# A change to a kernel

A Trainium2 kernel in Tile for eight cores. Each change is traced through the code before it is run; then its result is given, and at the end why.

## The inputs

From the reference program:

~~~python
kernel_name = 'mk_rec_standalone_d1_rec_r8_756f7b'
_drawn_inputs = setup_float32
def setup_float32(seed: int=0):
    np.random.seed(seed)
    _w = jnp.asarray
    def _rec_inputs():
        import jax
        import jax.numpy as jnp
        _rk = jax.random.key(0)
        r_x = -7.10856e-05 + 0.999911 * jax.random.normal(jax.random.fold_in(_rk, 1), (512, 512, 64), jnp.float32)
        return r_x
    r_x = _rec_inputs()
    def _L0_rec_setup():
        import jax, jax.numpy as jnp
        import numpy as np
        B, DIM, C = (256, 512, 64)
        INTER = DIM // 4
        EPS = 1e-05
        key = jax.random.key(0)
        ks = jax.random.split(key, 14)
        def n(k, shape, scale=0.05):
            return jax.random.normal(k, shape, dtype=jnp.float32) * scale
        return {'x': jax.random.normal(ks[0], (B, DIM, C), dtype=jnp.float32), 'W1': n(ks[1], (C, INTER, DIM)), 'b1': n(ks[2], (C, INTER)), 'g1': 1.0 + n(ks[3], (C, INTER)), 'be1': n(ks[4], (C, INTER)), 'm1': n(ks[5], (C, INTER)), 'v1': jax.random.uniform(ks[6], (C, INTER), dtype=jnp.float32, minval=0.5, maxval=1.5), 'W2': n(ks[7], (C, DIM, INTER)), 'b2': n(ks[8], (C, DIM)), 'g2': 1.0 + n(ks[9], (C, DIM)), 'be2': n(ks[10], (C, DIM)), 'm2': n(ks[11], (C, DIM)), 'v2': jax.random.uniform(ks[12], (C, DIM), dtype=jnp.float32, minval=0.5, maxval=1.5)}
    _L0_rec_all = _L0_rec_setup()
    _L0_rec_in = {k: v for k, v in _L0_rec_all.items() if k in ('W1', 'b1', 'g1', 'be1', 'm1', 'v1', 'W2', 'b2', 'g2', 'be2', 'm2', 'v2')}
    del _L0_rec_all
    return {'r_x': r_x, 'L0_rec_W1': _L0_rec_in['W1'], 'L0_rec_b1': _L0_rec_in['b1'], 'L0_rec_g1': _L0_rec_in['g1'], 'L0_rec_be1': _L0_rec_in['be1'], 'L0_rec_m1': _L0_rec_in['m1'], 'L0_rec_v1': _L0_rec_in['v1'], 'L0_rec_W2': _L0_rec_in['W2'], 'L0_rec_b2': _L0_rec_in['b2'], 'L0_rec_g2': _L0_rec_in['g2'], 'L0_rec_be2': _L0_rec_in['be2'], 'L0_rec_m2': _L0_rec_in['m2'], 'L0_rec_v2': _L0_rec_in['v2']}
def setup_float32(seed=0):
    import zlib
    import numpy as np
    out = dict(_drawn_inputs(seed))
    spreads = {}
    factors = {'L0_rec_b1': 5.659,
     'L0_rec_g1': 4.965,
     'L0_rec_be1': 5.899,
     'L0_rec_m1': 5.697,
     'L0_rec_g2': 200.0,
     'L0_rec_be2': 24.268,
     'L0_rec_v2': 21.836}
    for name, (base, spread) in spreads.items():
        noise = np.random.default_rng([zlib.crc32(name.encode()), seed]).standard_normal(out[name].shape)
        drawn = base * np.exp(spread * noise) if base else spread * noise
        out[name] = jnp.asarray(drawn.astype(out[name].dtype))
    for name, factor in factors.items():
        out[name] = (out[name] * factor).astype(out[name].dtype)
    return out
def setup_inputs():
    return {k: jnp.asarray(v).astype(jnp.bfloat16) for k, v in setup_float32(0).items()}
~~~

## The kernel

This version passes the check below.

~~~python
from contextlib import ExitStack
from concourse import bass, mybir
from concourse.kernels.custom_comms.operand import get_peer_info
from concourse.libnrt import ArmIdentity
from concourse.masks import make_identity
BF = mybir.dt.bfloat16
F32 = mybir.dt.float32
ACT = mybir.ActivationFunctionType
ALU = mybir.AluOpType
EPS = 1e-5
AXES = ("core_a", "core_b", "hbm")
def input_shard_spec():
    spec = {"r_x": (None, None, AXES)}
    for n in ("b1", "g1", "be1", "m1", "v1", "b2", "g2", "be2", "m2", "v2"):
        spec["L0_rec_" + n] = (AXES, None)
    return spec
def kernel(tc, ins, outs):
    nc = tc.nc
    ET = mybir.EngineType
    x = ins["r_x"]
    p = {k[len("L0_rec_"):]: v for k, v in ins.items() if k != "r_x"}
    out = outs[0]
    NC = 8
    NJ = 4
    NQ = 4
    NSLOT = 5
    NCH = NJ * NQ
    cuts = {0: (16, 16, 16, 16, 16, 16, 32), 1: (32, 32, 32, 32)}
    pieces = [(k, sum(cuts.get(k, (64, 64))[:i]), n) for k in range(NCH) for i, n in enumerate(cuts.get(k, (64, 64)))]
    arms = [ArmIdentity(k, n=128) for k in range(128)]
    by_logical = {a.logical: a for a in arms}
    def credit_table():
        rows = []
        for a in arms:
            row, used = [], 0
            if a.logical % 8 == 0:
                for r in (4, 5, 6, 7, 1, 2, 3):
                    to = by_logical[a.logical + r]
                    free = get_peer_info(a.pa, to.pa).peer_dma_mask & ~used
                    bit = free & -free
                    used |= bit
                    row.append((int(to), bit.bit_length() - 1))
            rows.append(tuple(row))
        return tuple(rows)
    table = credit_table()
    with ExitStack() as es:
        const = es.enter_context(tc.tile_pool(name="const", bufs=1))
        raw = es.enter_context(tc.tile_pool(name="raw", bufs=3))
        work = es.enter_context(tc.tile_pool(name="work", bufs=2))
        ypool = es.enter_context(tc.tile_pool(name="ypool", bufs=2 * NJ))
        tp = es.enter_context(tc.psum_pool(name="tp", bufs=3))
        hp = es.enter_context(tc.psum_pool(name="hp", bufs=2))
        yp = es.enter_context(tc.psum_pool(name="yp", bufs=3))
        recv = [const.tile([128, 7, 128, 8], BF, name=f"recv{s}") for s in range(NSLOT)]
        xn = [raw.tile([128, 512, NC], BF, name="x0", tag="raw")]
        W1n = raw.tile([128, NC, 512], BF, name="W1n", tag="raw")
        W2n = const.tile([128, NQ, 4, 2, 128], BF, name="W2n")
        W2r = const.tile([128, 3, 4, 2, 128], BF, name="W2r")
        relay = const.tile([128, 4, 2, 128], BF, name="relay")
        relay1 = const.tile([64, 256], BF, name="relay1")
        obuf = [const.tile([128, 64, 64], BF, name=f"o{i}") for i in range(4)]
        W1r = obuf[3][:, 0:16, :].rearrange("p d c -> p (d c)").rearrange("p (c d) -> p c d", c=2)
        W2r0 = obuf[3][:, 16:32, :].rearrange("p d c -> p (d c)").rearrange("p (c e i) -> p c e i", c=4, e=2)
        relay2 = obuf[2][0:64, 0:8, :].rearrange("p d c -> p (d c)")
        prm = const.tile([40, 5, 128], BF, name="prm")
        ident = const.tile([128, 128], BF, name="ident")
        w1v = p["W1"][:, :, :].rearrange("c i d -> i c d")
        w2v = p["W2"][:, :, :].rearrange("(r cp c2) (q p e) i -> r cp p q c2 (e i)", cp=2, c2=4, q=NQ, e=2)
        def load_w1(c0, rank):
            nc.sync.dma_start(out=W1n[:, c0:c0 + 2, :], in_=w1v[:, bass.ds(rank * NC + c0, 2), :])
        def w1_eighth(rank):
            c, h = divmod(rank // 2, 2)
            return slice(rank % 2 * 64, rank % 2 * 64 + 64), c, slice(h * 256, h * 256 + 256)
        def load_relay1():
            for arm in tc.SwitchCoreId([ET.SP], n=128):
                rank = arm.logical % 8
                i, c, d = w1_eighth(rank)
                nc.sync.dma_start(out=relay1[:] if rank else W1r[i, c, d], in_=w1v[i, 6 + c, d])
        def w2_quarter(rank):
            cp, c = divmod(rank // 2, 2)
            return slice(cp * 64, cp * 64 + 64), slice(c * 2, c * 2 + 2)
        def load_middle():
            for arm in tc.SwitchCoreId([ET.SP], n=128):
                rank = arm.logical % 8
                if rank == 0:
                    load_w1(4, 0)
                    load_x1(0)
                else:
                    if rank % 2 == 1:
                        _, c = w2_quarter(rank)
                        nc.sync.dma_start(
                            out=relay2.rearrange("p (c x) -> p c x", c=2), in_=w2v[0, rank // 4, :, 0, c, :]
                        )
                    else:
                        nc.sync.dma_start(
                            out=relay[0:64, 0:2, :, :].rearrange("p c e i -> p c (e i)"),
                            in_=w2v[0, 0, :, rank // 2, 0:2, :],
                        )
                    load_w2(W2n[:, 0, :, :, :], rank, 0)
                    load_w1(4, rank)
                    load_w1(6, rank)
        def load_x1(i):
            d = slice(i * 128, i * 128 + 128)
            nc.sync.dma_start(out=xn[1][:, d, :], in_=x[128:256, d, :])
        def load_w2(to, rank, q):
            for cp in range(2):
                nc.sync.dma_start(
                    out=to[cp * 64:cp * 64 + 64, :, :, :].rearrange("p c e i -> p c (e i)"), in_=w2v[rank, cp, :, q, :, :]
                )
        def load_p(eng, nm, layer):
            n = ("v", "g", "b", "m", "be").index(nm)
            if layer == 1:
                eng.dma_start(out=prm[32:40, n, :], in_=p[nm + "1"][:, :])
            else:
                eng.dma_start(
                    out=prm[0:32, n, :], in_=p[nm + "2"][:, :].flatten().rearrange("(r e) -> r e", e=128)
                )
        identf = const.tile([40, 40], F32, name="identf")
        pick = const.tile([128, NC * NQ], BF, name="pick")
        epsc = const.tile([40, 1], F32, name="epsc")
        st = const.tile([40, 2, 128], F32, name="st")
        sq = const.tile([40, 128], F32, name="sq")
        tmp = const.tile([40, 128], F32, name="tmpf")
        rs = const.tile([40, 128], F32, name="rs")
        hilo = const.tile([128, 128], BF, name="hilo")
        stT = const.tile([128, 2, 8], F32, name="stT")
        s2T = const.tile([128, 4, NQ, 2], F32, name="s2T")
        W1T = const.tile([128, NC, 4, 128], BF, name="W1T")
        W2T = const.tile([128, NQ, NC, 128], BF, name="W2T")
        warm = const.tile([128, 128], BF, name="warm")
        def w1_pair(c0, engines="v"):
            t = tp.tile([128, 2, 4, 128], BF, name="w1t", tag="tp")
            for c in range(2):
                for k in range(4):
                    nc.tensor.transpose(t[:, c, k, :], W1n[:, c0 + c, k * 128:(k + 1) * 128], ident[:])
            n = 2 // len(engines)
            for i, e in enumerate(engines):
                a, b = i * n, i * n + n
                (nc.scalar.copy if e == "a" else nc.vector.tensor_copy)(W1T[:, c0 + a:c0 + b, :, :], t[:, a:b, :, :])
        def w2_scale(q):
            if q > 0:
                with tc.If(pid != 0):
                    scale(nc.vector, W2n[:, q, :, :, :], q)
                return
            with tc.If(pid == 0) as first:
                scale(nc.vector, W2r0, q)
            with first.Else():
                scale(nc.vector, W2n[:, q, :, :, :], q)
        def scale(eng, w, q):
            s2 = s2T[:, :, q, :, None].to_broadcast([128, 4, 2, 128])
            eng.tensor_tensor(W2n[:, q, :, :, :], w, s2, op=ALU.mult)
        def scale_last():
            for arm in tc.SwitchCoreId([ET.Pool], n=128):
                if arm.logical % 8 == 0:
                    for q in (2, 3):
                        scale(nc.gpsimd, W2r[:, q - 1, :, :, :], q)
        def w2_turn(q, between=None):
            t = tp.tile([128, 4, 2, 128], BF, name="w2t", tag="tp")
            for c in range(4):
                for e in range(2):
                    nc.tensor.transpose(t[:, c, e, :], W2n[:, q, c, e, :], ident[:])
            if between:
                between()
            nc.vector.tensor_copy(
                W2T[:, q, :, :].rearrange("i (cp c) (e p) -> i cp c e p", cp=2, e=2),
                t[:].rearrange("i c e (cp p) -> i cp c e p", cp=2),
            )
        def x_part(j, xT, c0, k0, copy=None, spare=False):
            pool, tag = (hp, "h") if spare else (tp, "tp")
            t = pool.tile([128, 4, 2, 128], BF, name="xt", tag=tag)
            for c in range(4):
                for k in range(2):
                    d = slice((k0 + k) * 128, (k0 + k + 1) * 128)
                    nc.tensor.transpose(t[:, c, k, :], xn[j][:, d, c0 + c], ident[:])
            (copy or nc.vector.tensor_copy)(xT[:, :, k0:k0 + 2, :], t[:])
        def hidden_mm(xT, c0):
            ph = hp.tile([128, 2, 128], F32, name="ph", tag="h")
            for c in range(2):
                for k in range(4):
                    nc.tensor.matmul(
                        ph[:, c, :], W1T[:, c0 + c, k, :], xT[:, c0 % 4 + c, k, :], start=(k == 0), stop=(k == 3)
                    )
            return ph
        def hidden_act(ph, hT, c0):
            for c in range(2):
                hidden_act_1(ph[:, c, :], hT, c0 + c)
        def hidden_act_1(h, hT, c, vector=False):
            t, sc = stT[:, 1, c:c + 1], stT[:, 0, c:c + 1]
            if vector:
                nc.vector.tensor_scalar(hT[:, c, :], h, sc, t, op0=ALU.mult, op1=ALU.add)
                nc.vector.tensor_scalar(hT[:, c, :], hT[:, c, :], 0.0, None, op0=ALU.max)
            else:
                nc.scalar.activation(hT[:, c, :], h, ACT.Relu, bias=t, scale=sc)
        def hidden_split(xT, hT, c0, banks, vector=()):
            for c, (pool, tag) in zip((c0, c0 + 1), banks):
                ph = pool.tile([128, 128], F32, name="phs", tag=tag)
                for k in range(4):
                    nc.tensor.matmul(ph[:], W1T[:, c, k, :], xT[:, c % 4, k, :], start=(k == 0), stop=(k == 3))
                hidden_act_1(ph[:], hT, c, vector=(c in vector))
        def second_bias(q, c0, n=4, d0=0, d1=128, pool=yp, tag="y"):
            py = pool.tile([128, n, 2, (d1 - d0) // 2], F32, name="py", tag=tag)
            t2 = hilo[:].rearrange("r (e p) -> r e p", e=2)[:, :, d0 // 2:d1 // 2]
            for c in range(n):
                row = (c0 + c) * NQ + q
                nc.tensor.matmul(
                    py[:, c, :, :], pick[:, row:row + 1].to_broadcast([128, 128]), t2, start=(c == 0), stop=False
                )
            return py
        def second_mm(py, hT, q, c0, n=4, d0=0, d1=128):
            for c in range(n):
                w = W2T[:, q, c0 + c, :].rearrange("i (e p) -> i e p", e=2)[:, :, d0 // 2:d1 // 2]
                nc.tensor.matmul(py[:, c, :, :], hT[:, c0 + c, :], w, start=False, stop=(c == n - 1))
        def second_act(py, y, q, c0, n=4, d0=0, d1=128, at=0):
            d = slice(q % 2 * 128 + d0, q % 2 * 128 + d1)
            nc.scalar.activation(
                y[:, d, c0:c0 + n].rearrange("b (p e) c -> b c e p", e=2),
                py[:, :, :, (d0 - at) // 2:(d1 - at) // 2], ACT.Sigmoid,
            )
        def second(hT, y, q):
            for c0 in (0, 4):
                py = second_bias(q, c0)
                second_mm(py, hT, q, c0)
                second_act(py, y, q, c0)
        for j in range(1, NJ):
            xn.append(raw.tile([128, 512, NC], BF, name=f"x{j}", tag="raw"))
        def load_rest():
            for arm in tc.SwitchCoreId([ET.SP], n=128):
                rank = arm.logical % 8
                if rank == 0:
                    for i in range(1, 4):
                        load_x1(i)
                    for j, n in ((2, 2), (3, 2)):
                        for i in range(n):
                            d = slice(i * 512 // n, (i + 1) * 512 // n)
                            nc.sync.dma_start(out=xn[j][:, d, :], in_=x[j * 128:(j + 1) * 128, d, :])
                else:
                    if rank % 2 == 0:
                        for cp, c in ((0, slice(2, 4)), (1, slice(0, 4))):
                            nc.sync.dma_start(
                                out=relay[cp * 64:cp * 64 + 64, c, :, :].rearrange("p c e i -> p c (e i)"),
                                in_=w2v[0, cp, :, rank // 2, c, :],
                            )
                    for q in range(1, NQ):
                        load_w2(W2n[:, q, :, :, :], rank, q)
        def load_x_slowly(j, i):
            def part(ap):
                return ap.rearrange("p (g i r) c -> p i g (r c)", i=4, r=16)[:, i]
            nc.gpsimd.dma_start(out=part(xn[j][:]), in_=part(x[j * 128:(j + 1) * 128, :, :]))
        ys = {}
        def new_y(j, h):
            ys[j, h] = ypool.tile([128, 256, NC], BF, name="y", tag="y")
            return ys[j, h]
        keys = sorted({(k % NSLOT, d0) for k, d0, _ in pieces})
        cc = es.enter_context(
            tc.collective(
                replica_groups=[list(range(8))], shared_outs=[r[:] for r in recv] + [W1r, W2r0, W2r[:]],
                sems=len(keys) + NSLOT + 4,
            )
        )
        got = {(k, d0): cc.sems[keys.index((k % NSLOT, d0))] for k, d0, _ in pieces}
        credits = cc.sems[len(keys):-4]
        relayed1, relayed2, relayed, told = cc.sems[-4:]
        def inc_total(arm, base):
            return sum(
                get_peer_info(by_logical[base + r].pa, arm.pa).peer_dma_mask.bit_count() for r in range(1, 8)
            )
        def send_w1():
            for arm in tc.SwitchCoreId([ET.Pool], n=128):
                rank = arm.logical % 8
                to = by_logical[arm.logical - rank].pa
                if rank == 0:
                    cc.wait_entry_barrier(synchronizes=[recv[0][:]])
                else:
                    cc.remote_dma(
                        W1r[w1_eighth(rank)], relay1[:], remote_sem=relayed1, pid=to.pnc, routing_id=to.rid,
                        dma_engine_mask=get_peer_info(arm.pa, to).peer_dma_mask, local_sem=told,
                    )
        def take_weights():
            for arm in tc.SwitchCoreId([ET.Pool], n=128):
                rank = arm.logical % 8
                to = by_logical[arm.logical - rank].pa
                if rank == 0:
                    cc.wait_entry_barrier(synchronizes=[recv[0][:]])
                    n = sum(get_peer_info(by_logical[arm.logical + r].pa, to).peer_dma_mask.bit_count() for r in range(1, 8))
                    cc.wait_inc(relayed1, n, acquire=[W1r])
                    nc.gpsimd.tensor_copy(W1n[:, 6:8, :], W1r)
                    n = sum(get_peer_info(by_logical[arm.logical + r].pa, to).peer_dma_mask.bit_count() for r in (1, 3, 5, 7))
                    cc.wait_inc(relayed2, n, acquire=[W2r0])
                elif rank % 2 == 1:
                    cc.remote_dma(
                        W2r0[w2_quarter(rank)].rearrange("p c e i -> p (c e i)"), relay2,
                        remote_sem=relayed2, pid=to.pnc, routing_id=to.rid,
                        dma_engine_mask=get_peer_info(arm.pa, to).peer_dma_mask, local_sem=told,
                    )
        def pass_w2_on():
            for arm in tc.SwitchCoreId([ET.Pool], n=128):
                rank = arm.logical % 8
                to = by_logical[arm.logical - rank].pa
                if rank == 0:
                    cc.wait_entry_barrier(synchronizes=[recv[0][:]])
                    n = sum(get_peer_info(by_logical[arm.logical + r].pa, to).peer_dma_mask.bit_count() for r in (2, 4, 6))
                    cc.wait_inc(relayed, n, acquire=[W2r[:]])
                    scale(nc.gpsimd, W2r[:, 0, :, :, :], 1)
                elif rank % 2 == 0:
                    cc.remote_dma(
                        W2r[:, rank // 2 - 1, :, :, :].rearrange("p c e i -> p (c e i)"),
                        relay[:].rearrange("p c e i -> p (c e i)"),
                        remote_sem=relayed, pid=to.pnc, routing_id=to.rid,
                        dma_engine_mask=get_peer_info(arm.pa, to).peer_dma_mask, local_sem=told,
                    )
        def send(k):
            for kk, d0, nd in pieces:
                if kk == k:
                    send_piece(k, d0, nd, loads.get((k, d0 + nd), ()))
        loads = {
            (3, 64): [(2, 0)], (3, 128): [(2, 1)], (4, 64): [(2, 2)], (4, 128): [(2, 3)],
            (6, 64): [(3, 0)], (6, 128): [(3, 1)], (7, 64): [(3, 2)], (7, 128): [(3, 3)],
        }
        def send_piece(k, d0, nd, loads):
            sem = got[k, d0]
            j, q = divmod(k, NQ)
            s = k % NSLOT
            for arm in tc.SwitchCoreId([ET.Pool], n=128):
                rank = arm.logical % 8
                base = arm.logical - rank
                if rank == 0:
                    if k == 0 and d0 == 0:
                        cc.wait_entry_barrier(synchronizes=[recv[0][:]])
                    if k >= NSLOT and d0 == 0:
                        cc.wait_inc(credits[s], 1, block_collective=True)
                    cc.wait_inc(sem, inc_total(arm, base), acquire=[recv[s][:, :, d0:d0 + nd, :]])
                else:
                    if k >= NSLOT and d0 == 0:
                        cc.wait_inc(credits[s], 1, acquire=[recv[s][:]], block_collective=True)
                    to = by_logical[base].pa
                    info = get_peer_info(arm.pa, to)
                    dy = q % 2 * 128 + d0
                    cc.remote_dma(
                        recv[s][:, rank - 1, d0:d0 + nd, :].rearrange("p d c -> p (d c)"),
                        ys[j, q // 2][:, dy:dy + nd, :].rearrange("p d c -> p (d c)"),
                        remote_sem=sem, pid=to.pnc, routing_id=to.rid,
                        dma_engine_mask=info.peer_dma_mask, local_sem=told,
                    )
                    if k == 1:
                        nc.gpsimd.memset(xn[1][0:1, 4 * d0:4 * d0 + 1, 0:1], 0.0)
                    for j2, i in loads:
                        load_x_slowly(j2, i)
        def assemble(k, between=()):
            for kk, d0, nd in pieces:
                if kk == k:
                    for d in range(d0, d0 + nd, 64):
                        if between and (nd >= 64 or d % 64):
                            next(between, None)
                        assemble_piece(k, d, min(nd, 64))
        def assemble_piece(k, d0, nd):
            j, q = divmod(k, NQ)
            s = k % NSLOT
            with tc.If(pid == 0) as first:
                dy = q % 2 * 128 + d0
                o = obuf[(2 * k + d0 // 64) % 4][:, d0 % 64:d0 % 64 + nd, :]
                nc.vector.tensor_copy(o[:, :, 0:8], ys[j, q // 2][:, dy:dy + nd, :])
                nc.vector.tensor_copy(
                    o[:, :, 8:64].rearrange("p d (r c) -> p r d c", c=8), recv[s][:, :, d0:d0 + nd, :]
                )
                dq = q * 128 + d0
                nc.sync.dma_start(out=out[j * 128:(j + 1) * 128, dq:dq + nd, :], in_=o)
            if (k, d0) in ((0, 64), (0, 96), (1, 0), (1, 32)):
                with first.Else():
                    d = slice(4 * (d0 + k * 128 - 64), 4 * (d0 + k * 128 - 32))
                    nc.sync.dma_start(out=xn[1][:, d, :], in_=x[128:256, d, :])
        def block(j):
            hT = work.tile([128, NC, 128], BF, name="hT", tag="hT")
            y = None
            for c0 in (0, 4):
                xT = work.tile([128, 4, 4, 128], BF, name="xT", tag="xT")
                x_part(j, xT, c0, 0)
                x_part(j, xT, c0, 2)
                for c in (c0, c0 + 2):
                    hidden_act(hidden_mm(xT, c), hT, c)
                yield
            for h in range(2):
                y = new_y(j, h)
                second(hT, y, 2 * h)
                second(hT, y, 2 * h + 1)
                yield
        xT = [work.tile([128, 4, 4, 128], BF, name="xT", tag="xT") for _ in range(2)]
        hT = work.tile([128, NC, 128], BF, name="hT", tag="hT")
        y0 = new_y(0, 0)
        with tc.manual_schedule():
            nc.sync.dma_start(out=xn[0][:, 0:128, :], in_=x[0:128, 0:128, :])
            load_p(nc.scalar, "v", 2)
            nc.sync.dma_start(out=xn[0][:, 128:256, :], in_=x[0:128, 128:256, :])
            load_p(nc.scalar, "v", 1)
            nc.sync.dma_start(out=xn[0][:, 256:512, :], in_=x[0:128, 256:512, :])
            nc.vector.memset(warm[:], 0.0)
            nc.vector.memset(epsc[:], EPS)
            pid = nc.partition_id(engines=[ET.SP, ET.DVE])
            nc.scalar.preload_act_table(ACT.Sqrt)
            make_identity(nc, ident[:])
            load_p(nc.scalar, "g", 2)
            load_w1(0, pid)
            load_p(nc.scalar, "g", 1)
            load_p(nc.scalar, "m", 1)
            load_relay1()
            load_w1(2, pid)
            for nm, layer in (("m", 2), ("b", 2), ("b", 1), ("be", 2), ("be", 1)):
                load_p(nc.gpsimd, nm, layer)
            load_middle()
            nc.vector.tensor_copy(identf[:], ident[0:40, 0:40])
            nc.vector.tensor_tensor(pick[:], ident[:, 0:32], ident[:, 32:64], op=ALU.add)
            nc.vector.memset(hilo[:], 0.0)
            wp = yp.tile([128, 128], F32, name="wp", tag="y")
            l1 = slice(32, 40)
            l2 = slice(0, 32)
            def warm_up(n):
                for _ in range(n):
                    nc.tensor.matmul(wp[:], warm[:], warm[:], start=True, stop=True)
            warm_up(32)
            nc.scalar.activation(sq[:], prm[:, 0, :], ACT.Sqrt, bias=epsc[:])
            nc.scalar.preload_act_table(ACT.Sigmoid)
            nc.vector.reciprocal(rs[:], sq[:])
            x_part(0, xT[0], 0, 0)
            nc.vector.tensor_tensor(st[:, 0, :], rs[:], prm[:, 1, :], op=ALU.mult)
            for l in (l2, l1):
                nc.gpsimd.tensor_tensor(tmp[l, :], prm[l, 2, :], prm[l, 3, :], op=ALU.subtract)
            for l in (l2, l1):
                nc.gpsimd.tensor_tensor(tmp[l, :], tmp[l, :], st[l, 0, :], op=ALU.mult)
            send_w1()
            for l in (l2, l1):
                nc.gpsimd.tensor_tensor(st[l, 1, :], tmp[l, :], prm[l, 4, :], op=ALU.add)
            x_part(0, xT[1], 4, 0, nc.scalar.copy, spare=True)
            x_part(0, xT[0], 0, 2)
            x_part(0, xT[1], 4, 2, nc.scalar.copy, spare=True)
            w1_pair(0)
            pst = yp.tile([128, 2, 32], F32, name="pst", tag="y")
            for e in range(2):
                for cp in range(2):
                    nc.tensor.transpose(pst[cp * 64:cp * 64 + 64, e, :], st[l2, 0, e::2], identf[l2, l2])
            for cp in range(2):
                pp = slice(cp * 64, cp * 64 + 64)
                nc.scalar.copy(
                    s2T[pp, :, :, :],
                    pst[pp, :, :].rearrange("p e (cp c2 q) -> p cp c2 q e", cp=2, q=NQ)[:, cp, :, :, :],
                )
            hi = hilo[0:32, :].rearrange("r (e p) -> r p e", e=2)
            lo = hilo[32:64, :].rearrange("r (e p) -> r p e", e=2)
            t2e = st[l2, 1, :].rearrange("r (p e) -> r p e", e=2)
            nc.vector.tensor_copy(hi, t2e)
            nc.vector.tensor_tensor(lo, t2e, hi, op=ALU.subtract)
            take_weights()
            w1_pair(2)
            w2_scale(0)
            ph = hidden_mm(xT[0], 0)
            pst1 = yp.tile([128, 2, 8], F32, name="pst1", tag="y")
            for n in range(2):
                nc.tensor.transpose(pst1[:, n, :], st[l1, n, :], identf[l1, l1])
            nc.scalar.copy(stT[:], pst1[:])
            hidden_act(ph, hT, 0)
            py = second_bias(0, 0, 4, 0, 64)
            py4 = second_bias(0, 4, 4, 0, 64)
            hidden_act(hidden_mm(xT[0], 2), hT, 2)
            w1_pair(4)
            w1_pair(6)
            w2_turn(0)
            load_rest()
            hidden_split(xT[1], hT, 4, ((hp, "h"), (hp, "h")))
            pass_w2_on()
            hidden_split(xT[1], hT, 6, ((tp, "tp"), (yp, "y")), vector=(6,))
            second_mm(py, hT, 0, 0, 4, 0, 64)
            second_act(py, y0, 0, 0, 4, 0, 64)
            py = second_bias(0, 0, 8, 64, 128, tp, "tp")
            second_mm(py4, hT, 0, 4, 4, 0, 64)
            second_act(py4, y0, 0, 4, 4, 0, 16)
            second_act(py4, y0, 0, 4, 4, 16, 32)
            second_act(py4, y0, 0, 4, 4, 32, 64)
            second_mm(py, hT, 0, 0, 8, 64, 128)
            second_act(py, y0, 0, 0, 8, 64, 128, at=64)
            send(0)
            scale_last()
            w2_scale(1)
            w2_turn(1, lambda: [assemble_piece(0, d, 16) for d in (0, 16, 32, 48)])
            second(hT, y0, 1)
            send(1)
            assemble_piece(0, 64, 16)
            assemble_piece(0, 80, 16)
            w2_scale(2)
            assemble_piece(0, 96, 32)
            assemble_piece(1, 0, 32)
            w2_turn(2)
            y1 = new_y(0, 1)
            second(hT, y1, 2)
            send(2)
            assemble_piece(1, 32, 32)
            w2_scale(3)
            assemble_piece(1, 64, 32)
            w2_turn(3)
            second(hT, y1, 3)
            send(3)
            assemble_piece(1, 96, 32)
            steps = block(1)
            signalled = 0
            for k in range(1, NCH):
                j = k // NQ
                if k % NQ == 0 and j + 1 < NJ:
                    steps = block(j + 1)
                if k >= NQ:
                    send(k)
                if k < NCH - NSLOT + 1:
                    s = (k - 1) % NSLOT
                    credit = cc.remote_sem_update_broadcast(
                        credits[s], signals=table, release=[recv[s][:]], local_sem=told
                    )
                    signalled += credit.ins.local_sem_inc()
                if k in (2, 3):
                    assemble(k, steps)
                elif k > 3:
                    assemble(k)
                    if j + 1 < NJ:
                        next(steps)
            for arm in tc.SwitchCoreId([ET.Pool], n=128):
                rank = arm.logical % 8
                done, sources = signalled, []
                if rank != 0:
                    mask = get_peer_info(arm.pa, by_logical[arm.logical - rank].pa).peer_dma_mask
                    done += mask.bit_count() * (len(pieces) + 2)
                    sources = [y[:] for y in ys.values()] + [relay[:], relay1[:], relay2]
                cc.wait_inc(told, done, acquire_for_writing=sources, block_collective=True)
~~~

## The check

Each version is built for the chip and then run in the instruction-level simulator with its race detector on. The run must end, and the outputs must be finite and agree with the reference within bounds. A version can fail by a data race, a semaphore race, a deadlock, NaN or inf, wrong values, a read of memory that it has not written, or a refusal by the build. The simulator fills memory that was never written with NaN and refuses most reads of bytes that still belong to an earlier tile. Tile gives a tile its slot at its first write; tiles of one tag take their slots in the order in which the code first writes them, while other ready work may be reordered; a deadlock over slots is found when the kernel is built.

## Change 1, to the kernel above

~~~diff
--- before.py
+++ after.py
@@ -254,11 +254,11 @@
         cc = es.enter_context(
             tc.collective(
                 replica_groups=[list(range(8))], shared_outs=[r[:] for r in recv] + [W1r, W2r0, W2r[:]],
-                sems=len(keys) + NSLOT + 4,
+                sems=len(keys) + 5,
             )
         )
         got = {(k, d0): cc.sems[keys.index((k % NSLOT, d0))] for k, d0, _ in pieces}
-        credits = cc.sems[len(keys):-4]
+        credits = [cc.sems[len(keys)]] * NSLOT
         relayed1, relayed2, relayed, told = cc.sems[-4:]
         def inc_total(arm, base):
             return sum(
~~~

### Trace

1. Hunks, in diff order.
   - `sems=len(keys) + NSLOT + 4` becomes `len(keys) + 5`: four fewer collective semaphores.
   - `credits = cc.sems[len(keys):-4]` becomes `[cc.sems[len(keys)]] * NSLOT`: one semaphore under five names. It touches `credits[s]` in `send_piece` and in the final loop's broadcast. No tile, bank, pool tag or shape changes.

2. Are the indices right? There are len(keys)+5 semaphores. `got` uses 0 to len(keys)-1, the credit is at len(keys), and `cc.sems[-4:]` begins at len(keys)+1. There is no overlap with `relayed1, relayed2, relayed, told`, and `credits[s]` is defined for s = 0..4. The numbering closes.

3. Increments. `if k < NCH - NSLOT + 1` with NCH=16 and NSLOT=5 gives k = 1..11. Each trip issues one broadcast on `credits[(k - 1) % NSLOT]` with `release=[recv[s][:]]`: k=1 releases slot 0, k=2 slot 1, k=5 slot 4, k=6 slot 0, k=11 slot 0. Only arms with `a.logical % 8 == 0` have a nonempty row, so rank 0 signals each of seven peers once per trip.

4. Waits. `send_piece` waits once per chunk, at `d0 == 0`, for k = 5..15: `cc.wait_inc(credits[s], 1, acquire=[recv[s][:]], block_collective=True)`. That is eleven waits against eleven increments, in slot order 0,1,2,3,4,0,...,0. Totals agree, so no shortage follows from the count. Rank 0 also executes a wait although its printed table row names only peers; how that wait is served is not in the printed lines, and its number is unchanged.

5. Could the wait order cause a deadlock? The credit for chunk k's slot is signalled at trip k-4, before send(k). The final wait, k=15, pairs with the eleventh credit at k=11. Nothing is circular, so a hang closes on those counts.

6. Which increment can meet which wait in the original? Slot 0 gets credits at k=1, 6 and 11. The credit at k=6 releases `recv[0]` after chunk 5 arrived from every peer, and each peer sends chunk 5 only after its wait on slot 0's first credit. Two increments of one original semaphore are therefore separated by a round trip through the wait. That is the property to test after the change.

7. The same test after the change. Rank 0 issues credits at k=1, 2, 3 and 4 before it reaches send(5); between them stand waits for chunks 4 and assembly work, but no peer wait on a credit. A peer's first credit wait is send(5). So four increments of the one semaphore, releasing slots 0, 1, 2 and 3, may all be pending when a peer waits for its first one. The wait means "slot 0 is free", yet any of the four can raise the semaphore by 1.

8. Does the transport order them? The table gives a peer the same `bit` on every trip, so its signals name the same DMA engine. The Trainium skill's DMA page says a semaphore increment is a strongly ordered write that lands after earlier writes of that SDMA engine, which favours in-order arrival. The same page warns that two in-flight DMAs on one semaphore let a wait be met by the wrong one, and asks for one semaphore per in-flight slot. Whether the race detector credits the engine order between separate remote updates is not printed; no printed wait supplies it.

9. A middle trip: send(8), slot 3, needs the fourth increment, from k=4. By then rank 0 may already have issued those for k=5, 6 and 7 as chunks 5 to 7 arrive, since a peer passes its earlier waits first. The fourth wait can again see several pending increments. The pattern lasts until the last credits.

10. Data effects. If arrivals keep issue order, wait n is met by credit n, and the acquired `recv[s]` is the released one. If not, a peer could write `recv[0][:, rank - 1, ...]` while rank 0's `assemble_piece` still reads it. In practice slot 0's credit is issued several chunks before, so wrong numbers are improbable. `told` receives the same `signalled` total and is awaited once at the end; it closes.

11. Weighing. Indices, counts and progress all close. What remains is step 7: four independently issued remote increments, nowhere separated by a wait, can satisfy a wait that stands for one slot. The five separate semaphores held exactly that apart. The forecast is a semaphore race, met first at send(5); the doubt is the per-engine ordering of step 8, which a detector may accept.

Verdict before the run: it fails with a semaphore race (chance of passing: 27 in 100).

### Result

The version failed with a semaphore race.

~~~text
concourse.bass_interp.WorkerRaceCondition: Worker process crashed during simulation: 1 (exit code 1), 2 (exit code 1), 3 (exit code 1), 4 (exit code 1), 5 (exit code 1), 6 (exit code 1), 7 (exit code 1), 8 (exit code 1)
Worker 1 raised bass_rust.SemaphoreRace: Pool (I-21216) waits for semaphore $118 collective_17_88 >= 1, which can be met by core 0 (I-5181) (incremented it to 1) and also by core 0 (I-5851) (incremented it to 4): on hardware the wait may pass after either.
(The other workers' errors are in this exception's `raised`, and on stderr.)
~~~

## Trying a fix

Step 7 found this: semaphore $118 is the shared credit, I-21216 a Pool wait for its first count, and core 0's I-5181 and I-5851 bring it to 1 and 4. Each later broadcast must follow every core's previous credit wait, which chunk k's arrival and rank 0's own send(k) prove.

~~~diff
--- before.py
+++ after.py
@@ -506,14 +506,14 @@
                 if k >= NQ:
                     send(k)
-                if k < NCH - NSLOT + 1:
-                    s = (k - 1) % NSLOT
-                    credit = cc.remote_sem_update_broadcast(
-                        credits[s], signals=table, release=[recv[s][:]], local_sem=told
-                    )
-                    signalled += credit.ins.local_sem_inc()
                 if k in (2, 3):
                     assemble(k, steps)
                 elif k > 3:
                     assemble(k)
+                    if k < NCH - 1:
+                        s = (k + 1) % NSLOT
+                        credit = cc.remote_sem_update_broadcast(
+                            credits[s], signals=table, release=[recv[s][:], recv[k % NSLOT][:]], local_sem=told
+                        )
+                        signalled += credit.ins.local_sem_inc()
                     if j + 1 < NJ:
                         next(steps)
~~~

Broadcasts at k=4..14 still number eleven and free slots 4+1 mod 5=0 through 0. Releasing recv[k % NSLOT] after assemble(k) puts each behind all peers' chunk k, hence behind their credit waits; send(k) covers rank 0. Each credit precedes send(k+1), so no cycle appears. The risk is that naming a second buffer in release is treated differently, or that a new order exposes another wait. The ordering argument outweighs it. Chance of passing: 83 in 100.

The patched version was refused by the build.

~~~text
(Matmult: I-1132)Source Kernel "test_kernel:timed_kernel"File "kernel.py",line 438 [INTERNAL_ERROR] [NCC_IBIR151] PSUM partition on transpose matrix multiplication outputs must be 0, got partition 64 instead! - Please open a support ticket at https:/issues/new. You may also be able to obtain more information using the 'XLA_IR_DEBUG' and 'XLA_HLO_DEBUG' environment variables.
~~~

### A second try, on top of the first

The run reports no semaphore race, but the build's refusal does not show whether the first patch cleared it. NCC_IBIR151 concerns Matmult I-1132, at line 438 of kernel.py: a transpose whose PSUM output starts at partition 64. The only printed transposes that can are those into pst[cp * 64:cp * 64 + 64, e, :], at cp = 1. Neither the change nor the first patch touched them, so why the refusal shows only now is not known. Both cp passes transpose the same st[l2, 0, e::2], so rows 64 to 127 repeat rows 0 to 63. The repair transposes once into rows 0 to 63 and lets both copies read those, each keeping its own [:, cp] columns. The other transposes start at partition 0.

~~~diff
--- before.py
+++ after.py
@@ -435,11 +435,10 @@
             pst = yp.tile([128, 2, 32], F32, name="pst", tag="y")
             for e in range(2):
-                for cp in range(2):
-                    nc.tensor.transpose(pst[cp * 64:cp * 64 + 64, e, :], st[l2, 0, e::2], identf[l2, l2])
+                nc.tensor.transpose(pst[0:64, e, :], st[l2, 0, e::2], identf[l2, l2])
             for cp in range(2):
                 pp = slice(cp * 64, cp * 64 + 64)
                 nc.scalar.copy(
                     s2T[pp, :, :, :],
-                    pst[pp, :, :].rearrange("p e (cp c2 q) -> p cp c2 q e", cp=2, q=NQ)[:, cp, :, :, :],
+                    pst[0:64, :, :].rearrange("p e (cp c2 q) -> p cp c2 q e", cp=2, q=NQ)[:, cp, :, :, :],
                 )
             hi = hilo[0:32, :].rearrange("r (e p) -> r p e", e=2)
~~~

Every transpose now writes PSUM from partition 0, and s2T keeps its values. The copy for cp = 1 reads partitions 0 to 63 and writes 64 to 127, a shift like the one the kernel makes into hilo[32:64, :]. No pool or count changes. The remaining risks are another build refusal behind this one and the delayed credits, whose order the simulator may not yet have judged. Chance of passing: 77 in 100.

The patched version passed the check.

The patched version passed and was not run on a chip. The credit patch cures the race and keeps four semaphores fewer, but gives up overlap: from chunk 5, each send waits for rank 0's reads of the chunk before. It passed only together with the transpose patch. Try 1's "must follow every core's previous credit wait" is too strong: order after the counted increments would also do. The refusal's late appearance stays unexplained.

## Why change 1 failed

The deciding rule is the detector's: a remote increment that the wait does not count, and that nothing orders before the wait, after it or after the increments that it counts, is reported. It is safe when ordered after the wait, or after the increments that the wait counted. In the kernel before the change, one semaphore per slot put a whole round of slots, and so a peer's wait, between two credits on it.

The table gives each peer the same engine bit every trip, and the Trainium skill's DMA page lands a semaphore increment only after that engine's earlier writes, so the n-th count should mean the n-th credit; not run. On a chip this should do no harm: only the checker objects.

The build's one refusal is given by its message: the PSUM output of that transpose must start at partition 0; the kernel before the change holds the same transpose and passed.

The trace in hindsight. The forecast was right. Step 7 decided it: four increments can be pending before the wait in `send(5)`. Step 7 is false in "between them stand waits for chunks 4": rank 0's `cc.wait_inc(sem, ..., acquire=...)` there executes nothing and holds rank 0's later reads and writes of `recv[s]`. Step 9 is false in "for k=5, 6 and 7 as chunks 5 to 7 arrive": credit k releases the slot of chunk k-1, so these need chunks 4, 5 and 6. The doubt of step 8 is settled for the detector: an order after the counted credits would have sufficed, but the shared engine bit does not supply it. For the chip it is not run. Step 10 is false in "a peer could write": n counts include the n-th credit or a later one, and rank 0 issues its credits in the order of the code, each after the reads of the slot that it frees, so n counts in any order mean that slot n's credit was issued. Step 4 left rank 0's own credit wait to unprinted lines. The patched version keeps one semaphore and passed, so sharing it was harmless once each later credit followed the wait before it.

To carry over. When per-slot credit semaphores are merged into one, count how many remote credits can be issued before the receiver's first wait; more than one, with nothing that orders the later ones after that wait or after the increments that it counts, is reported as a semaphore race even if the totals match.
